# A change to a kernel

A Trainium2 kernel in raw Bass. Each change is traced through the code before it is run; then its result is given, and at the end why.

## The inputs

From the reference program:

~~~python
kernel_name = 'mk_adj_ffn_d1_adj_r2_e9e28b'
~~~

The reference program's inputs, by name, type and shape:

~~~text
x: float32 [4096, 128]
adj: int32 [4096, 4096]
L0_gnn_weight: float32 [256, 128]
L0_gnn_bias: float32 [128]
L0_ffn_Wr: float32 [128, 8]
L0_ffn_br: float32 [8]
L0_ffn_W1: float32 [8, 128, 256]
L0_ffn_b1: float32 [8, 256]
L0_ffn_W2: float32 [8, 256, 128]
L0_ffn_b2: float32 [8, 128]
L0_ffn_gamma: float32 [128]
L0_ffn_beta: float32 [128]
~~~

## The kernel

This version passes the check below. Parts that the changes do not touch are left out, as marked.

~~~python
import math
from contextlib import ExitStack
import concourse.bass as bass
from concourse import mybir
from concourse.alu_op_type import AluOpType as ALU
F32 = mybir.dt.float32
F32R = mybir.dt.float32r
F16 = mybir.dt.float16
I32 = mybir.dt.int32
U32 = mybir.dt.uint32
ACT = mybir.ActivationFunctionType
AX = mybir.AxisListType
def gnn_moe_kernel(nc, x, adj, gnn_weight, gnn_bias, Wr, br, W1, b1, W2, b2, gamma, beta, out):
    P = 128
    Q, L = 4, 32
    N, D = x.shape
    E, _, F = W1.shape
    T = N // P
    QS = N // Q
    NB = T // 2
    BR = QS // NB
    SPLIT = 4096.0
    EPS = 1e-5
    CAPACITY = float(math.ceil(N * 1.25 / E))
    TOPK = 2
    NC = F // P
    HC = TOPK * NC
    TC = 4
    NF = T // TC
    FW = TC * P
    LAST = NB - 1
    PEEL = 5
    with ExitStack() as ctx:
        def sb(name, shape, dt=F32):
            return ctx.enter_context(nc.sbuf_tensor(name, shape, dt))
        def sem(name):
            return ctx.enter_context(nc.semaphore(name))
# ... lines 38 to 43 left out
        x_res = sb("x_res", [P, T, D])
        xs = sb("xs", [P, T, D])
        xn_hi = sb("xn_hi", [P, T * P], F32R)
# ... lines 47 to 49 left out
        b1_rows = sb("b1_rows", [E * NC, P])
        b1_all = sb("b1_all", [P, E * NC])
# ... lines 52 to 54 left out
        br_all = sb("br_all", [P, E])
        gamma_all = sb("gamma_all", [P, D])
        beta_all = sb("beta_all", [P, D])
        ident = sb("ident", [P, P])
        ident16 = sb("ident16", [P, P], F16)
        lane_mask = sb("lane_mask", [P, L])
        split_const = sb("split_const", [P, P])
        neg_half = sb("neg_half", [P, 8])
        eps_const = sb("eps_const", [P, TC])
        bn6 = sb("bn6", [P, T, 6])
        mv1 = sb("mv1", [P, T, 2])
        rstd1 = sb("rstd1", [P, T])
        bn6b = sb("bn6b", [P, 2, 6])
        x2_stage = [sb(f"x2_stage{s}", [P, 2, D]) for s in range(2)]
        xn_stage = [sb(f"xn_stage{s}", [P, 2, D]) for s in range(2)]
# ... lines 70 to 72 left out
        rdeg = [sb(f"rdeg{s}", [P, 2]) for s in range(2)]
        agg_sb = sb("agg_sb", [P, 2 * P])
        xs_t = sb("xs_t", [P, 2 * P])
        col_sum = sb("col_sum", [P, NB])
        route = sb("route", [P, 24, E])
        top_idx = sb("top_idx", [P, 8], U32)
        b1_sel = sb("b1_sel", [P, TOPK, NC])
# ... lines 80 to 84 left out
        hid = [[free3[:, (s * HC + k) * FW:(s * HC + k + 1) * FW] for k in range(HC)] for s in range(2)]
        w1_all = free[:, 0:E * F]
        w2_all = free[:, E * F:E * F + E * NC * D].rearrange("p (k d) -> p k d", k=E * NC)
        b2_all = free[:, E * F + E * NC * D:E * F + E * NC * D + E * D]
        free1 = adj_raw[1][:, :, :, :].rearrange("p k e s -> p (k e s)").bitcast(F32)
        def slots(n):
            return [free1[:, (n + s) * FW:(n + s + 1) * FW].rearrange("p (t d) -> p t d", t=TC) for s in range(2)]
        skip, ysum, centred, result = slots(0), slots(2), slots(4), slots(6)
        bn6c = [sb(f"bn6c{s}", [P, TC, 6]) for s in range(2)]
        mv3 = [sb(f"mv3_{s}", [P, TC, 2]) for s in range(2)]
        var3 = [sb(f"var3_{s}", [P, TC]) for s in range(2)]
        rstd3 = [sb(f"rstd3_{s}", [P, TC]) for s in range(2)]
        bank = [ctx.enter_context(nc.psum_tensor(f"bank{i}", [P, 512], F32)) for i in range(8)]
        p_agg = [bank[0], bank[1]]
        p_xst, p_nb, p_self, p_deg = bank[2], bank[4], bank[5], bank[5][:, 2 * P:2 * P + 2]
        p_xnt = [bank[3][:, 0:2 * P], bank[6][:, 0:2 * P]]
        p_logit = bank[7]
        x_in = sem("x_in")
        weights_in = sem("weights_in")
        eps_set = sem("eps_set")
        late_in = sem("late_in")
        xn2_kept = sem("xn2_kept")
        adj_in = [[sem(f"adj_in{s}_{k}") for k in range(Q)] for s in range(2)]
        consts_done = sem("consts_done")
# ... lines 109 to 126 left out
        bn2_done = sem("bn2_done")
# ... lines 128 to 130 left out
        norm2_done = sem("norm2_done")
        xnt_done = sem("xnt_done")
        xnt_copied = sem("xnt_copied")
        xn_lo_done = sem("xn_lo_done")
        w1_ready = sem("w1_ready")
        b1_ready = sem("b1_ready")
        beta_added = sem("beta_added")
        chain = sem("chain")
        wr_scaled = sem("wr_scaled")
        b1_turned = sem("b1_turned")
        logits_done = sem("logits_done")
        exp_asked = sem("exp_asked")
# ... lines 143 to 146 left out
        y_mm_done = sem("y_mm_done")
        skip_done = sem("skip_done")
        ysum_done = sem("ysum_done")
        bn3_done = sem("bn3_done")
        stats3_done = sem("stats3_done")
        var3_done = sem("var3_done")
        rstd3_done = sem("rstd3_done")
        centred_done = sem("centred_done")
        result_done = sem("result_done")
        stored = [sem(f"stored{s}") for s in range(2)]
        x_q = x.rearrange("(q b a) f -> q a b f", q=Q, b=T, a=L)
        out_q = out.rearrange("(q b a) f -> q a b f", q=Q, b=T, a=L)
        adj_v = adj.rearrange("(k n c e) (q s) -> n k e q c s", k=Q, n=NB, c=L, e=2, q=Q)
        block = ctx.enter_context(nc.Block())
        def live(b):
            return not isinstance(b, int) or 0 <= b < NB
        @block.sync
        def _(sp):
            for q in range(2):
                sp.dma_start(x_res[32 * q:32 * q + 32, :, :], x_q[q]).then_inc(x_in, 16)
            def load_adj(b, s, k):
                if not isinstance(b, int) or b >= 2:
                    sp.wait_ge(cast_done, 8 * b - 14 + 2 * k)
                for e in range(2):
                    sp.dma_start(adj_raw[s][:, k, e, :], adj_v[b, k, e]).then_inc(adj_in[s][k], 16)
            for b in range(2):
                for k in range(Q):
                    load_adj(b, b, k)
            with sp.Fori(2, NB - 1, 2) as b0:
                for s in range(2):
                    for k in range(Q):
                        load_adj(b0 + s, s, k)
            sp.wait_ge(cast_done, 8 * LAST)
            sp.dma_start(w1_all.rearrange("d (e f) -> d e f", e=E), W1.rearrange("e d f -> d e f"))\
              .then_inc(late_in, 16)
            sp.dma_start(w2_all, W2.rearrange("e (c f) d -> f (e c) d", c=NC)).then_inc(late_in, 16)
            sp.dma_start(b2_all, b2.rearrange("e d -> (e d)").partition_broadcast(P)).then_inc(late_in, 16)
            for f in range(NF):
                sp.wait_ge(result_done, TC * (f + 1))
                for q in range(Q):
                    sp.dma_start(out_q[q][:, TC * f:TC * f + TC, :], result[f % 2][32 * q:32 * q + 32, :, :])\
                      .then_inc(stored[f % 2], 16)
            for s in range(2):
                sp.wait_ge(stored[s], 16 * Q * NF // 2)
        @block.scalar
        def _(act):
            for q in range(2, Q):
                act.dma_start(x_res[32 * q:32 * q + 32, :, :], x_q[q]).then_inc(x_in, 16)
            for g in range(4):
                act.wait_ge(norm1_done, 8 * (g + 1))
                act.activation(xs_parts[:, 8 * g:8 * g + 8, 0, :], xs[:, 8 * g:8 * g + 8, :], ACT.Copy)\
                   .then_inc(high_done, 1)
            def cast(s, k, e):
                act.activation(adj_pair[:, k, :, e], adj_raw[s][:, k, e, :], ACT.Copy,
                               accum_out=deg_part[s][:, k, e:e + 1]).then_inc(cast_done, 1)
            def keep_high(b, s):
                act.wait_ge(xnt_done, b + 1)
                act.activation(xn_hi[:, bass.ds(b * 2 * P, 2 * P)], p_xnt[s], ACT.Copy,
                               accum_out=col_sum[:, bass.ds(b, 1)]).then_inc(xnt_copied, 1)
            def copies(g, s):
                if live(g):
                    act.wait_ge(xst_done, g + 1)
                    if not isinstance(g, int) or g >= 1:
                        act.wait_ge(self_done, g)
                    act.activation(xs_t[:, :], p_xst[:, 0:2 * P], ACT.Copy).then_inc(xst_copied, 1)
                if live(g - 1):
                    b = g - 1
                    act.wait_ge(agg_done, b + 1)
                    if not isinstance(b, int) or b >= 1:
                        act.wait_ge(nb_done, b)
                    act.activation(agg_sb[:, :].rearrange("p (h k a) -> p k h a", h=2, k=Q),
                                   p_agg[1 - s][:, 0:2 * P]
                                   .rearrange("p (k h a) -> p k h a", k=Q, h=2), ACT.Copy).then_inc(agg_copied, 1)
            def step(g, s):
                if live(g):
                    if not isinstance(g, int) or g >= 2:
                        act.wait_ge(spread_done, 2 * g - 2)
                    for k in range(Q):
                        act.wait_ge(adj_in[s][k], 16 * (g - s) + 32)
                        if not isinstance(g, int) or g >= 1:
                            act.wait_ge(turned, 4 * g - 3 + k)
                        cast(s, k, 0)
                        cast(s, k, 1)
                        if isinstance(g, int) and g == LAST and k == 2:
                            copies(g, s)
                if not isinstance(g, int) or g != LAST:
                    copies(g, s)
                if live(g - 4):
                    keep_high(g - 4, s)
# ... lines 236 to 238 left out
                for j in range(2):
                    step(g0 + j, (PEEL + j) % 2)
            step(LAST, LAST % 2)
            for b in range(NB - 4, NB - 2):
                keep_high(b, b % 2)
            copies(NB, NB % 2)
            for b in range(NB - 2, NB):
                keep_high(b, b % 2)
            act.wait_ge(exp_asked, 1)
            act.activation(route[:, 2, :], route[:, 0, :], ACT.Exp, bias=route[:, 1, 0:1],
                           accum_out=route[:, 3, 0:1]).then_inc(exp_done, 1)
            act.wait_ge(exp_asked, 2)
            act.activation(route[:, 10, :], route[:, 8, :], ACT.Exp, bias=route[:, 9, 0:1],
                           accum_out=route[:, 11, 0:1]).then_inc(exp_done, 1)
# ... lines 253 to 270 left out
        def _(pool):
            for dst, src in (
# ... lines 273 to 279 left out
                pool.dma_start(dst, src).then_inc(weights_in, 16)
            pool.memset(ident[:, :], 0.0).then_inc(pool_step, 1)
            pool.memset(neg_half[:, :], -0.5).then_inc(pool_step, 1)
            pool.memset(eps_const[:, :], EPS).then_inc(eps_set, 1)
            pool.memset(split_const[:, :], SPLIT).then_inc(consts_done, 1)
            pool.wait_ge(pool_step, 2)
            pool.affine_select(out=ident[:, :], in_=ident[:, :], compare_op=ALU.not_equal, fill=1.0, base=0,
                               pattern=[[-1, P]], channel_multiplier=1).then_inc(consts_done, 1)
            pool.wait_ge(consts_done, 2)
            pool.tensor_copy(ident16[:, :], ident[:, :]).then_inc(consts_done, 1)
            pool.tensor_tensor(lane_mask[:, :], ident[:, 0:L], ident[:, L:2 * L], ALU.add).then_inc(pool_step, 1)
            for q in range(2, Q):
# ... lines 292 to 305 left out
            def step(g, s):
                if live(g - 3):
                    b = g - 3
                    pool.wait_ge(stats2_done, 2 * b + 2)
                    pool.tensor_tensor(var2[:, :], mv2[1 - s][:, :, 1], eps_const[:, 0:2], ALU.add).then_inc(var2_done, 1)
                    pool.wait_ge(var2_done, b + 1)
                    pool.tensor_tensor(rstd2[1 - s][:, :], var2[:, :], neg_half[:, 0:2], ALU.pow)\
                        .then_inc(rstd2_done, 1)
                if live(g):
                    pool.wait_ge(cast_done, 8 * g + 8)
                    if not isinstance(g, int) or g >= 2:
                        pool.wait_ge(self_done, g - 1)
                    for h in range(2):
                        pool.tensor_tensor(
                            deg_spread[s][:, h, :, :, :],
                            lane_mask[:, 16 * h:16 * h + 16].unsqueeze(1).unsqueeze(3).broadcast_to([P, Q, 16, 2]),
                            deg_part[s][:, :, :].unsqueeze(2).broadcast_to([P, Q, 16, 2]), ALU.mult)\
                            .then_inc(spread_done, 1)
                if live(g - 3):
                    pool.wait_ge(norm2_done, 2 * b + 2)
                    pool.tensor_copy(xs[:, bass.ds(2 * b, 2), :], xn_stage[1 - s][:, :, :]).then_inc(xn2_kept, 1)
                    pool.tensor_tensor(x_res[:, bass.ds(2 * b, 2), :], x2_stage[1 - s][:, :, :], beta_all[:, :].unsqueeze(1).broadcast_to([P, 2, D]), ALU.add)\
                        .then_inc(beta_added, 1)
            pool.wait_ge(weights_in, 16 * 7)
            pool.wait_ge(eps_set, 1)
            pool.wait_ge(low_done, 4)
            for g in range(PEEL):
# ... lines 333 to 339 left out
            def skips(f, s):
                pool.tensor_tensor(skip[s], xs[:, bass.ds(TC * f, TC), :],
                                   b2_sel[:, :].unsqueeze(1).broadcast_to([P, TC, D]), ALU.add)\
                    .then_inc(skip_done, 1)
            def rstds(f, s):
                pool.wait_ge(stats3_done, TC * (f + 1))
                pool.tensor_tensor(var3[s][:, :], mv3[s][:, :, 1], eps_const[:, :], ALU.add).then_inc(var3_done, 1)
                pool.wait_ge(var3_done, f + 1)
                pool.tensor_tensor(rstd3[s][:, :], var3[s][:, :], neg_half[:, 0:TC], ALU.pow)\
                    .then_inc(rstd3_done, 1)
            pool.wait_ge(sel_done, 1)
            pool.wait_ge(xn2_kept, NB)
            skips(0, 0)
            skips(1, 1)
            with pool.Fori(0, NF - 3, 2) as f0:
                for s in range(2):
                    rstds(f0 + s, s)
                    pool.wait_ge(ysum_done, f0 + s + 1)
                    skips(f0 + s + 2, s)
            rstds(NF - 2, 0)
            rstds(NF - 1, 1)
        @block.vector
        def _(dve):
            dve.wait_ge(x_in, 16 * Q)
# ... lines 364 to 382 left out
                              adj_pair[:, k, :, :].rearrange("p s e -> p (s e)").bitcast(U32)).then_inc(turned, 1)
            def self_term(b, s):
                dve.wait_ge(self_done, b + 1)
                if not isinstance(b, int) or b >= 2:
                    dve.wait_ge(beta_added, b - 1)
                dve.scalar_tensor_tensor(x2_stage[s][:, :, :], p_self[:, 0:2 * P].rearrange("p (h d) -> p h d", h=2),
                                         1.0 / SPLIT, x_res[:, bass.ds(2 * b, 2), :], ALU.mult, ALU.add)\
                   .then_inc(self_added, 1)
                dve.reciprocal(rdeg[s][:, :], p_deg[:, 0:2]).then_inc(self_added, 1)
            def residual_and_stats(b, s):
                dve.wait_ge(nb_done, b + 1)
                dve.wait_ge(self_added, 2 * b + 2)
                for h in range(2):
                    xh = x2_stage[s][:, h, :]
                    dve.scalar_tensor_tensor(xh, p_nb[:, h * P:h * P + P], rdeg[s][:, h:h + 1], xh,
                                             ALU.mult, ALU.add).then_inc(x2_done, 1)
                dve.wait_ge(x2_done, 2 * b + 2)
                for h in range(2):
                    dve.bn_stats(bn6b[:, h, :], x2_stage[s][:, h, :]).then_inc(bn2_done, 1)
            def aggregate_stats(s):
                for h in range(2):
                    dve.bn_aggr(mv2[s][:, h, :], bn6b[:, h, :]).then_inc(stats2_done, 1)
            def normalise(b, s):
                dve.wait_ge(rstd2_done, b + 1)
                dve.wait_ge(stats2_done, 2 * b + 2)
                if not isinstance(b, int) or b >= 2:
                    dve.wait_ge(xnt_done, b - 1)
                    dve.wait_ge(xn2_kept, b - 1)
                for h in range(2):
                    dve.tensor_scalar(xn_stage[s][:, h, :],
                                      x2_stage[s][:, h, :],
                                      mv2[s][:, h, 0:1], rstd2[s][:, h:h + 1],
                                      ALU.subtract, ALU.mult).then_inc(norm2_done, 1)
            def low_part(b, s):
                dve.wait_ge(xnt_copied, b + 1)
                cols = bass.ds(b * 2 * P, 2 * P)
                dve.tensor_tensor(xn_lo[:, cols], p_xnt[s], xn_hi[:, cols].bitcast(F32), ALU.subtract)\
                   .then_inc(xn_lo_done, 1)
            def step(g, s):
                if live(g - 3):
                    dve.wait_ge(bn2_done, 2 * g - 4)
                if live(g):
                    if not isinstance(g, int) or g >= 2:
                        dve.wait_ge(agg_done, g - 1)
                    turn(g, s, 0)
                if live(g - 3):
                    aggregate_stats(1 - s)
                if live(g):
                    turn(g, s, 1)
                    turn(g, s, 2)
                if live(g - 3):
                    normalise(g - 3, 1 - s)
                if live(g - 2):
                    residual_and_stats(g - 2, s)
                if live(g):
                    turn(g, s, 3)
                if live(g - 4):
                    low_part(g - 4, s)
                if live(g - 1):
                    self_term(g - 1, 1 - s)
# ... lines 443 to 448 left out
            for b in range(NB - 3, NB):
                s = b % 2
                dve.wait_ge(bn2_done, 2 * b + 2)
                aggregate_stats(s)
                if b == NB - 2:
                    self_term(LAST, LAST % 2)
                    low_part(NB - 4, NB % 2)
                normalise(b, s)
                if b + 1 < NB:
                    if b == NB - 2:
                        low_part(NB - 3, 1 - NB % 2)
                    residual_and_stats(b + 1, 1 - s)
            for b in range(NB - 2, NB):
                low_part(b, b % 2)
            links = [0]
            def link(ins):
                links[0] += 1
                ins.then_inc(chain, 1)
                dve.wait_ge(chain, links[0])
            def row(i, n=E):
                return route[:, i, 0:n]
            dve.wait_ge(weights_in, 16 * 7)
            dve.wait_ge(b1_turned, 1)
            link(dve.tensor_copy(b1_all[:, :], p_logit[:, P:P + E * NC]))
            dve.wait_ge(xnt_copied, NB)
            link(dve.reduce_sum(row(20, 1), col_sum[:, :], AX.X))
            dve.tensor_scalar(row(21), wr[:, :], row(20, 1), 1.0 / (N * SPLIT), ALU.mult, ALU.mult).then_inc(wr_scaled, 1)
            dve.wait_ge(logits_done, 1)
            link(dve.tensor_tensor(row(0), p_logit[:, 0:E], br_all[:, :], ALU.add))
            link(dve.reduce_max(row(17, 1), row(0), AX.X))
            dve.tensor_scalar(row(1, 1), row(17, 1), -1.0, None, ALU.mult).then_inc(exp_asked, 1)
            dve.wait_ge(exp_done, 1)
            link(dve.reciprocal(row(4, 1), row(3, 1)))
            link(dve.tensor_scalar(row(5), row(2), row(4, 1), None, ALU.mult))
            link(dve.tensor_scalar(row(6), row(5), float(N), None, ALU.mult))
            link(dve.reciprocal(row(7), row(6)))
            link(dve.tensor_scalar(row(18), row(7), CAPACITY, 1.0, ALU.mult, ALU.min))
            link(dve.tensor_tensor(row(8), row(5), row(18), ALU.mult))
            link(dve.reduce_max(row(17, 1), row(8), AX.X))
            dve.tensor_scalar(row(9, 1), row(17, 1), -1.0, None, ALU.mult).then_inc(exp_asked, 1)
            dve.wait_ge(exp_done, 2)
            link(dve.reciprocal(row(4, 1), row(11, 1)))
            link(dve.tensor_scalar(row(12), row(10), row(4, 1), None, ALU.mult))
            link(dve.max(row(13), row(12)))
            link(dve.max_index(top_idx[:, :], row(13), row(12)))
            dve.tensor_scalar(row(14, 1), row(13, 1), -1.0, None, ALU.mult).then_inc(exp_asked, 1)
            chosen = [dve.value_load(top_idx[0:1, k:k + 1], min_val=0, max_val=E - 1) for k in range(TOPK)]
            dve.wait_ge(late_in, 48)
            for k in range(TOPK):
                dve.tensor_copy(w1_hi[:, k * F:k * F + F], w1_all[:, bass.ds(chosen[k] * F, F)]).then_inc(w1_ready, 1)
                dve.wait_ge(w1_ready, 2 * k + 1)
                dve.tensor_tensor(w1_lo[:, k * F:k * F + F], w1_all[:, bass.ds(chosen[k] * F, F)],
                                  w1_hi[:, k * F:k * F + F].bitcast(F32), ALU.subtract).then_inc(w1_ready, 1)
# ... lines 502 to 511 left out
                                   ALU.mult))
            dve.scalar_tensor_tensor(b2_sel[:, :], b2_all[:, bass.ds(chosen[1] * D, D)], route[:, 19, 1:2],
                                     b2_sel[:, :], ALU.mult, ALU.add).then_inc(sel_done, 1)
            def add_up(f, s):
                dve.wait_ge(y_mm_done, TC * f + TC)
                dve.wait_ge(skip_done, f + 1)
                dve.tensor_tensor(ysum[s], bank[4 + s][:, :].rearrange("p (t d) -> p t d", t=TC), skip[s],
                                  ALU.add).then_inc(ysum_done, 1)
                dve.wait_ge(ysum_done, f + 1)
                for t in range(TC):
                    dve.bn_stats(bn6c[s][:, t, :], ysum[s][:, t, :]).then_inc(bn3_done, 1)
            def centre(f, s):
                for t in range(TC):
                    dve.bn_aggr(mv3[s][:, t, :], bn6c[s][:, t, :]).then_inc(stats3_done, 1)
                dve.wait_ge(stats3_done, TC * f + TC)
                for t in range(TC):
                    dve.scalar_tensor_tensor(centred[s][:, t, :], ysum[s][:, t, :], mv3[s][:, t, 0:1],
                                             gamma_all[:, :], ALU.subtract, ALU.mult).then_inc(centred_done, 1)
            def emit(f, s):
                dve.wait_ge(rstd3_done, f + 1)
                dve.wait_ge(centred_done, TC * f + TC)
                if not isinstance(f, int) or f >= 2:
                    dve.wait_ge(stored[s], 8 * Q * (f - s))
                for t in range(TC):
                    dve.scalar_tensor_tensor(result[s][:, t, :], centred[s][:, t, :], rstd3[s][:, t:t + 1],
                                             x_res[:, bass.ds(TC * f + t, 1), :].rearrange("p o d -> p (o d)"),
                                             ALU.mult, ALU.add).then_inc(result_done, 1)
            def pipelined(f, s):
                add_up(f, s)
                dve.wait_ge(bn3_done, TC * f + TC)
                emit(f - 1, 1 - s)
                centre(f, s)
            dve.wait_ge(beta_added, NB)
            add_up(0, 0)
            dve.wait_ge(bn3_done, TC)
            centre(0, 0)
            pipelined(1, 1)
            pipelined(2, 0)
            with dve.Fori(3, NF - 2, 2) as f0:
                pipelined(f0, 1)
                pipelined(f0 + 1, 0)
            pipelined(NF - 1, 1)
            emit(NF - 1, 1)
        @block.tensor
        def _(pe):
            pe.wait_ge(weights_in, 16 * 7)
            pe.wait_ge(consts_done, 3)
            pe.transpose(p_logit[:, P:P + E * NC], b1_rows[:, :], ident[0:E * NC, 0:E * NC]).then_inc(b1_turned, 1)
            def aggregate(g, s, tiles, k0=0, k1=Q):
                for b in tiles:
                    if isinstance(g, int) and g == 0 and b % 8 == 0:
                        pe.wait_ge(low_done, b // 8 + 1)
                    for part in range(2):
                        mm = pe.matmul(p_agg[s][:, 2 * L * k0:2 * L * k1].rearrange("p (k r) -> p k r", k=k1 - k0),
                                       xs_parts[:, b, part, :], adj_t[s][:, k0:k1, b, :],
                                       start=(b == 0 and part == 0), stop=(b == T - 1 and part == 1))
                return mm
# ... lines 569 to 577 left out
            def own_part(g, s):
                pe.wait_ge(xst_copied, g + 1)
                if not isinstance(g, int) or g >= 1:
                    pe.wait_ge(self_added, 2 * g)
                for h in range(2):
                    pe.matmul(p_self[:, h * P:h * P + P], xs_t[:, h * P:h * P + P], wg[:, 1, :],
                              start=True, stop=False)
                    pe.matmul(p_self[:, h * P:h * P + P], split_const[0:1, :], bg_row[0:1, :],
                              start=False, stop=True)
                pe.wait_ge(spread_done, 2 * g + 2)
                for h in range(2):
                    mm = pe.matmul(p_deg[:, h:h + 1], deg_spread[s][:, h, :, :, :].rearrange("p k a e -> p (k a e)"),
                                   split_const[:, 0:1], start=True, stop=True)
                mm.then_inc(self_done, 1)
            def neighbour_part(b):
# ... lines 593 to 595 left out
                for h in range(2):
                    mm = pe.matmul(p_nb[:, h * P:h * P + P], agg_sb[:, h * P:h * P + P], wg[:, 0, :],
                                   start=True, stop=True)
                mm.then_inc(nb_done, 1)
            def turn_xn(b, s):
                pe.wait_ge(norm2_done, 2 * b + 2)
                if not isinstance(b, int) or b >= 2:
                    pe.wait_ge(xn_lo_done, b - 1)
                for h in range(2):
                    mm = pe.transpose(p_xnt[s][:, h * P:h * P + P], xn_stage[s][:, h, :], ident[:, :])
                mm.then_inc(xnt_done, 1)
            def step(g, s):
                cut = isinstance(g, int) and LAST - 1 <= g <= LAST
                if live(g):
                    pe.wait_ge(turned, 4 * g + (2 if cut else 4))
                    if not isinstance(g, int) or g >= 2:
                        pe.wait_ge(agg_copied, g - 1)
# ... lines 613 to 620 left out
                if live(g):
                    if cut:
                        pe.wait_ge(turned, 4 * g + 3)
                        aggregate(g, s, range(T), 2, 3)
                    own_part(g, s)
                    if not isinstance(g, int) or g < LAST:
                        turn_xs(g + 1)
                    else:
                        turn_xn(g - 2, s)
                    if cut:
                        pe.wait_ge(turned, 4 * g + 4)
                        aggregate(g, s, range(T), 3, 4).then_inc(agg_done, 1)
# ... lines 633 to 640 left out
                    step(g0 + j, (PEEL + j) % 2)
            for g in range(NB - 3, NB):
                step(g, g % 2)
            turn_xn(NB - 2, NB % 2)
            neighbour_part(LAST)
            turn_xn(LAST, LAST % 2)
            pe.wait_ge(wr_scaled, 1)
            pe.matmul(p_logit[:, 0:E], split_const[:, :], route[:, 21, :], start=True, stop=True).then_inc(logits_done, 1)
            pe.wait_ge(xn_lo_done, NB)
            def hidden(f):
                for k in range(HC):
                    if isinstance(f, int) and f == 0 and k % NC == 0:
                        pe.wait_ge(w1_ready, 2 * (k // NC) + 2)
                    if not isinstance(f, int) or f >= 1:
                        pe.wait_ge(gelu_done, HC * f - HC + k + 1)
                    ks, cols = slice(k * P, k * P + P), bass.ds(f * FW, FW)
                    pe.matmul(bank[k][:, :], w1_hi[:, ks], xn_hi[:, cols], start=True, stop=False)
                    pe.matmul(bank[k][:, :], w1_hi[:, ks], xn_lo[:, cols], start=False, stop=False)
                    pe.matmul(bank[k][:, :], w1_lo[:, ks], xn_hi[:, cols], start=False, stop=True)\
                        .then_inc(hid_mm_done, 1)
            def combine(f, s):
                if not isinstance(f, int) or f >= 2:
                    pe.wait_ge(ysum_done, f - 1)
                pe.wait_ge(gelu_done, HC * f + HC)
                for t in range(TC):
                    for k in range(HC):
                        mm = pe.matmul(bank[4 + s][:, t * P:t * P + P], hid[s][k][:, t * P:t * P + P],
                                       w2_sel[:, k, :], start=(k == 0), stop=(k == HC - 1))
                    mm.then_inc(y_mm_done, 1)
            hidden(0)
            hidden(1)
# ... lines 672 to 683 left out
_INS = ['x', 'adj', 'L0_gnn_weight', 'L0_gnn_bias', 'L0_ffn_Wr', 'L0_ffn_br', 'L0_ffn_W1', 'L0_ffn_b1',
        'L0_ffn_W2', 'L0_ffn_b2', 'L0_ffn_gamma', 'L0_ffn_beta']
_OUTS = [((4096, 128), 'float32')]
def kernel(**inputs):
# ... lines 688 to 693 left out
    for name in _INS:
        a = _np.ascontiguousarray(inputs[name])
        arrays[f"in_{name}_dram"] = a
        args.append(nc.dram_tensor(f"in_{name}_dram", a.shape, _mybir.dt.from_np(a.dtype), kind="ExternalInput").ap())
    for i, (shape, dtype) in enumerate(_OUTS):
        dt = _mybir.dt.from_np(_np.dtype(dtype))
        args.append(nc.dram_tensor(f"out_{i}_dram", shape, dt, kind="ExternalOutput").ap())
# ... lines 701 to 704 left out
~~~

## The check

Each version is built for the chip and then run in the instruction-level simulator with its race detector on. The run must end, and the outputs must be finite and agree with the reference within bounds. A version can fail by a data race, a semaphore race, a deadlock, NaN or inf, wrong values, a read of memory that it has not written, or a refusal by the build. The simulator fills memory that was never written with NaN and refuses most reads of bytes that still belong to an earlier tile.

## Change 1, to the kernel above

~~~diff
--- before.py
+++ after.py
@@ -60,7 +60,8 @@
         lane_mask = sb("lane_mask", [P, L])
         split_const = sb("split_const", [P, P])
         neg_half = sb("neg_half", [P, 8])
-        eps_const = sb("eps_const", [P, TC])
+        eps_const = sb("eps_const", [P, 2])
+        ones_col = sb("ones_col", [P, 1])
         bn6 = sb("bn6", [P, T, 6])
         mv1 = sb("mv1", [P, T, 2])
         rstd1 = sb("rstd1", [P, T])
@@ -73,7 +74,6 @@
         rdeg = [sb(f"rdeg{s}", [P, 2]) for s in range(2)]
         agg_sb = sb("agg_sb", [P, 2 * P])
         xs_t = sb("xs_t", [P, 2 * P])
-        col_sum = sb("col_sum", [P, NB])
         route = sb("route", [P, 24, E])
         top_idx = sb("top_idx", [P, 8], U32)
         b1_sel = sb("b1_sel", [P, TOPK, NC])
@@ -87,21 +87,24 @@
         w2_all = free[:, E * F:E * F + E * NC * D].rearrange("p (k d) -> p k d", k=E * NC)
         b2_all = free[:, E * F + E * NC * D:E * F + E * NC * D + E * D]
         free1 = adj_raw[1][:, :, :, :].rearrange("p k e s -> p (k e s)").bitcast(F32)
-        def slots(n):
-            return [free1[:, (n + s) * FW:(n + s + 1) * FW].rearrange("p (t d) -> p t d", t=TC) for s in range(2)]
-        skip, ysum, centred, result = slots(0), slots(2), slots(4), slots(6)
-        bn6c = [sb(f"bn6c{s}", [P, TC, 6]) for s in range(2)]
-        mv3 = [sb(f"mv3_{s}", [P, TC, 2]) for s in range(2)]
-        var3 = [sb(f"var3_{s}", [P, TC]) for s in range(2)]
-        rstd3 = [sb(f"rstd3_{s}", [P, TC]) for s in range(2)]
+        def slots(n, tiles):
+            return [free1[:, n * FW + s * tiles * D:n * FW + (s + 1) * tiles * D].rearrange("p (t d) -> p t d", t=tiles)
+                    for s in range(2)]
+        skip, ysum, centred, result = slots(0, TC), slots(2, 2), slots(3, 2), slots(4, 2)
+        bn6c = [sb(f"bn6c{h}", [P, 2, 6]) for h in range(2)]
+        mv3 = [sb(f"mv3_{h}", [P, 2, 2]) for h in range(2)]
+        var3 = [sb(f"var3_{h}", [P, 2]) for h in range(2)]
+        rstd3 = [sb(f"rstd3_{h}", [P, 2]) for h in range(2)]
         bank = [ctx.enter_context(nc.psum_tensor(f"bank{i}", [P, 512], F32)) for i in range(8)]
         p_agg = [bank[0], bank[1]]
         p_xst, p_nb, p_self, p_deg = bank[2], bank[4], bank[5], bank[5][:, 2 * P:2 * P + 2]
         p_xnt = [bank[3][:, 0:2 * P], bank[6][:, 0:2 * P]]
-        p_logit = bank[7]
+        p_col, p_logit, p_b1 = bank[7][:, 0:1], bank[7][:, 8:8 + E], bank[7][:, P:P + E * NC]
+        p_y = [[bank[4 + 2 * s + h][:, 0:2 * P] for h in range(2)] for s in range(2)]
         x_in = sem("x_in")
         weights_in = sem("weights_in")
         eps_set = sem("eps_set")
+        ones_set = sem("ones_set")
         late_in = sem("late_in")
         xn2_kept = sem("xn2_kept")
         adj_in = [[sem(f"adj_in{s}_{k}") for k in range(Q)] for s in range(2)]
@@ -136,6 +139,7 @@
         b1_ready = sem("b1_ready")
         beta_added = sem("beta_added")
         chain = sem("chain")
+        col_summed = sem("col_summed")
         wr_scaled = sem("wr_scaled")
         b1_turned = sem("b1_turned")
         logits_done = sem("logits_done")
@@ -153,11 +157,15 @@
         rstd3_done = sem("rstd3_done")
         centred_done = sem("centred_done")
         result_done = sem("result_done")
-        stored = [sem(f"stored{s}") for s in range(2)]
+        stored = [sem(f"stored{h}") for h in range(2)]
         x_q = x.rearrange("(q b a) f -> q a b f", q=Q, b=T, a=L)
-        out_q = out.rearrange("(q b a) f -> q a b f", q=Q, b=T, a=L)
+        out_t = out.rearrange("(q b a) f -> b q a f", q=Q, b=T, a=L)
         adj_v = adj.rearrange("(k n c e) (q s) -> n k e q c s", k=Q, n=NB, c=L, e=2, q=Q)
         block = ctx.enter_context(nc.Block())
+        def x2_of(b, s):
+            return x_res[:, 2 * b:2 * b + 2, :] if isinstance(b, int) and b >= LAST - 1 else x2_stage[s][:, :, :]
+        def xn2_of(b, s):
+            return xs[:, 2 * b:2 * b + 2, :] if isinstance(b, int) and b >= LAST - 3 else xn_stage[s][:, :, :]
         def live(b):
             return not isinstance(b, int) or 0 <= b < NB
         @block.sync
@@ -181,13 +189,13 @@
               .then_inc(late_in, 16)
             sp.dma_start(w2_all, W2.rearrange("e (c f) d -> f (e c) d", c=NC)).then_inc(late_in, 16)
             sp.dma_start(b2_all, b2.rearrange("e d -> (e d)").partition_broadcast(P)).then_inc(late_in, 16)
-            for f in range(NF):
-                sp.wait_ge(result_done, TC * (f + 1))
-                for q in range(Q):
-                    sp.dma_start(out_q[q][:, TC * f:TC * f + TC, :], result[f % 2][32 * q:32 * q + 32, :, :])\
-                      .then_inc(stored[f % 2], 16)
-            for s in range(2):
-                sp.wait_ge(stored[s], 16 * Q * NF // 2)
+            for p in range(2 * NF):
+                h = p % 2
+                sp.wait_ge(result_done, 2 * p + 2)
+                for t in range(2):
+                    sp.dma_start(out_t[2 * p + t], result[h][:, t, :]).then_inc(stored[h], 16)
+            for h in range(2):
+                sp.wait_ge(stored[h], 16 * 2 * NF)
         @block.scalar
         def _(act):
             for q in range(2, Q):
@@ -201,8 +209,8 @@
                                accum_out=deg_part[s][:, k, e:e + 1]).then_inc(cast_done, 1)
             def keep_high(b, s):
                 act.wait_ge(xnt_done, b + 1)
-                act.activation(xn_hi[:, bass.ds(b * 2 * P, 2 * P)], p_xnt[s], ACT.Copy,
-                               accum_out=col_sum[:, bass.ds(b, 1)]).then_inc(xnt_copied, 1)
+                act.activation(xn_hi[:, bass.ds(b * 2 * P, 2 * P)], p_xnt[s], ACT.Copy)\
+                   .then_inc(xnt_copied, 1)
             def copies(g, s):
                 if live(g):
                     act.wait_ge(xst_done, g + 1)
@@ -239,10 +247,9 @@
                 for j in range(2):
                     step(g0 + j, (PEEL + j) % 2)
             step(LAST, LAST % 2)
-            for b in range(NB - 4, NB - 2):
-                keep_high(b, b % 2)
+            keep_high(NB - 4, NB % 2)
             copies(NB, NB % 2)
-            for b in range(NB - 2, NB):
+            for b in range(NB - 3, NB):
                 keep_high(b, b % 2)
             act.wait_ge(exp_asked, 1)
             act.activation(route[:, 2, :], route[:, 0, :], ACT.Exp, bias=route[:, 1, 0:1],
@@ -281,6 +288,7 @@
             pool.memset(ident[:, :], 0.0).then_inc(pool_step, 1)
             pool.memset(neg_half[:, :], -0.5).then_inc(pool_step, 1)
             pool.memset(eps_const[:, :], EPS).then_inc(eps_set, 1)
+            pool.memset(ones_col[:, :], 1.0).then_inc(ones_set, 1)
             pool.memset(split_const[:, :], SPLIT).then_inc(consts_done, 1)
             pool.wait_ge(pool_step, 2)
             pool.affine_select(out=ident[:, :], in_=ident[:, :], compare_op=ALU.not_equal, fill=1.0, base=0,
@@ -323,9 +331,11 @@
                             .then_inc(spread_done, 1)
                 if live(g - 3):
                     pool.wait_ge(norm2_done, 2 * b + 2)
-                    pool.tensor_copy(xs[:, bass.ds(2 * b, 2), :], xn_stage[1 - s][:, :, :]).then_inc(xn2_kept, 1)
-                    pool.tensor_tensor(x_res[:, bass.ds(2 * b, 2), :], x2_stage[1 - s][:, :, :], beta_all[:, :].unsqueeze(1).broadcast_to([P, 2, D]), ALU.add)\
+                    pool.tensor_tensor(x_res[:, bass.ds(2 * b, 2), :], x2_of(b, 1 - s),
+                                       beta_all[:, :].unsqueeze(1).broadcast_to([P, 2, D]), ALU.add)\
                         .then_inc(beta_added, 1)
+                    if not isinstance(b, int) or b < LAST - 3:
+                        pool.tensor_copy(xs[:, bass.ds(2 * b, 2), :], xn_stage[1 - s][:, :, :]).then_inc(xn2_kept, 1)
             pool.wait_ge(weights_in, 16 * 7)
             pool.wait_ge(eps_set, 1)
             pool.wait_ge(low_done, 4)
@@ -341,23 +351,25 @@
                 pool.tensor_tensor(skip[s], xs[:, bass.ds(TC * f, TC), :],
                                    b2_sel[:, :].unsqueeze(1).broadcast_to([P, TC, D]), ALU.add)\
                     .then_inc(skip_done, 1)
-            def rstds(f, s):
-                pool.wait_ge(stats3_done, TC * (f + 1))
-                pool.tensor_tensor(var3[s][:, :], mv3[s][:, :, 1], eps_const[:, :], ALU.add).then_inc(var3_done, 1)
-                pool.wait_ge(var3_done, f + 1)
-                pool.tensor_tensor(rstd3[s][:, :], var3[s][:, :], neg_half[:, 0:TC], ALU.pow)\
+            def rstds(p, h):
+                pool.wait_ge(stats3_done, 2 * p + 2)
+                pool.tensor_tensor(var3[h][:, :], mv3[h][:, :, 1], eps_const[:, :], ALU.add).then_inc(var3_done, 1)
+                pool.wait_ge(var3_done, p + 1)
+                pool.tensor_tensor(rstd3[h][:, :], var3[h][:, :], neg_half[:, 0:2], ALU.pow)\
                     .then_inc(rstd3_done, 1)
             pool.wait_ge(sel_done, 1)
-            pool.wait_ge(xn2_kept, NB)
+            pool.wait_ge(xn2_kept, LAST - 3)
+            pool.wait_ge(norm2_done, 2 * NB)
             skips(0, 0)
             skips(1, 1)
             with pool.Fori(0, NF - 3, 2) as f0:
                 for s in range(2):
-                    rstds(f0 + s, s)
-                    pool.wait_ge(ysum_done, f0 + s + 1)
+                    for h in range(2):
+                        rstds((f0 + s) * 2 + h, h)
+                    pool.wait_ge(ysum_done, (f0 + s) * 2 + 2)
                     skips(f0 + s + 2, s)
-            rstds(NF - 2, 0)
-            rstds(NF - 1, 1)
+            for p in range(2 * NF - 4, 2 * NF):
+                rstds(p, p % 2)
         @block.vector
         def _(dve):
             dve.wait_ge(x_in, 16 * Q)
@@ -383,9 +395,9 @@
                               adj_pair[:, k, :, :].rearrange("p s e -> p (s e)").bitcast(U32)).then_inc(turned, 1)
             def self_term(b, s):
                 dve.wait_ge(self_done, b + 1)
-                if not isinstance(b, int) or b >= 2:
+                if not isinstance(b, int) or 2 <= b < LAST - 1:
                     dve.wait_ge(beta_added, b - 1)
-                dve.scalar_tensor_tensor(x2_stage[s][:, :, :], p_self[:, 0:2 * P].rearrange("p (h d) -> p h d", h=2),
+                dve.scalar_tensor_tensor(x2_of(b, s), p_self[:, 0:2 * P].rearrange("p (h d) -> p h d", h=2),
                                          1.0 / SPLIT, x_res[:, bass.ds(2 * b, 2), :], ALU.mult, ALU.add)\
                    .then_inc(self_added, 1)
                 dve.reciprocal(rdeg[s][:, :], p_deg[:, 0:2]).then_inc(self_added, 1)
@@ -393,24 +405,23 @@
                 dve.wait_ge(nb_done, b + 1)
                 dve.wait_ge(self_added, 2 * b + 2)
                 for h in range(2):
-                    xh = x2_stage[s][:, h, :]
+                    xh = x2_of(b, s)[:, h, :]
                     dve.scalar_tensor_tensor(xh, p_nb[:, h * P:h * P + P], rdeg[s][:, h:h + 1], xh,
                                              ALU.mult, ALU.add).then_inc(x2_done, 1)
                 dve.wait_ge(x2_done, 2 * b + 2)
                 for h in range(2):
-                    dve.bn_stats(bn6b[:, h, :], x2_stage[s][:, h, :]).then_inc(bn2_done, 1)
+                    dve.bn_stats(bn6b[:, h, :], x2_of(b, s)[:, h, :]).then_inc(bn2_done, 1)
             def aggregate_stats(s):
                 for h in range(2):
                     dve.bn_aggr(mv2[s][:, h, :], bn6b[:, h, :]).then_inc(stats2_done, 1)
             def normalise(b, s):
                 dve.wait_ge(rstd2_done, b + 1)
                 dve.wait_ge(stats2_done, 2 * b + 2)
-                if not isinstance(b, int) or b >= 2:
+                if not isinstance(b, int) or 2 <= b < LAST - 3:
                     dve.wait_ge(xnt_done, b - 1)
                     dve.wait_ge(xn2_kept, b - 1)
                 for h in range(2):
-                    dve.tensor_scalar(xn_stage[s][:, h, :],
-                                      x2_stage[s][:, h, :],
+                    dve.tensor_scalar(xn2_of(b, s)[:, h, :], x2_of(b, s)[:, h, :],
                                       mv2[s][:, h, 0:1], rstd2[s][:, h:h + 1],
                                       ALU.subtract, ALU.mult).then_inc(norm2_done, 1)
             def low_part(b, s):
@@ -450,16 +461,16 @@
                 s = b % 2
                 dve.wait_ge(bn2_done, 2 * b + 2)
                 aggregate_stats(s)
-                if b == NB - 2:
+                if b + 1 == LAST:
                     self_term(LAST, LAST % 2)
+                    normalise(b, s)
                     low_part(NB - 4, NB % 2)
-                normalise(b, s)
-                if b + 1 < NB:
-                    if b == NB - 2:
-                        low_part(NB - 3, 1 - NB % 2)
+                    residual_and_stats(LAST, LAST % 2)
+                elif b + 1 < LAST:
                     residual_and_stats(b + 1, 1 - s)
-            for b in range(NB - 2, NB):
-                low_part(b, b % 2)
+                    normalise(b, s)
+                else:
+                    normalise(b, s)
             links = [0]
             def link(ins):
                 links[0] += 1
@@ -469,20 +480,21 @@
                 return route[:, i, 0:n]
             dve.wait_ge(weights_in, 16 * 7)
             dve.wait_ge(b1_turned, 1)
-            link(dve.tensor_copy(b1_all[:, :], p_logit[:, P:P + E * NC]))
-            dve.wait_ge(xnt_copied, NB)
-            link(dve.reduce_sum(row(20, 1), col_sum[:, :], AX.X))
+            dve.wait_ge(col_summed, 1)
+            link(dve.tensor_copy(row(20, 1), p_col))
             dve.tensor_scalar(row(21), wr[:, :], row(20, 1), 1.0 / (N * SPLIT), ALU.mult, ALU.mult).then_inc(wr_scaled, 1)
+            link(dve.tensor_copy(b1_all[:, :], p_b1))
+            for b in range(NB - 3, NB):
+                low_part(b, b % 2)
             dve.wait_ge(logits_done, 1)
-            link(dve.tensor_tensor(row(0), p_logit[:, 0:E], br_all[:, :], ALU.add))
+            link(dve.tensor_tensor(row(0), p_logit, br_all[:, :], ALU.add))
             link(dve.reduce_max(row(17, 1), row(0), AX.X))
             dve.tensor_scalar(row(1, 1), row(17, 1), -1.0, None, ALU.mult).then_inc(exp_asked, 1)
             dve.wait_ge(exp_done, 1)
             link(dve.reciprocal(row(4, 1), row(3, 1)))
             link(dve.tensor_scalar(row(5), row(2), row(4, 1), None, ALU.mult))
-            link(dve.tensor_scalar(row(6), row(5), float(N), None, ALU.mult))
-            link(dve.reciprocal(row(7), row(6)))
-            link(dve.tensor_scalar(row(18), row(7), CAPACITY, 1.0, ALU.mult, ALU.min))
+            link(dve.reciprocal(row(7), row(5)))
+            link(dve.tensor_scalar(row(18), row(7), CAPACITY / N, 1.0, ALU.mult, ALU.min))
             link(dve.tensor_tensor(row(8), row(5), row(18), ALU.mult))
             link(dve.reduce_max(row(17, 1), row(8), AX.X))
             dve.tensor_scalar(row(9, 1), row(17, 1), -1.0, None, ALU.mult).then_inc(exp_asked, 1)
@@ -492,9 +504,10 @@
             link(dve.max(row(13), row(12)))
             link(dve.max_index(top_idx[:, :], row(13), row(12)))
             dve.tensor_scalar(row(14, 1), row(13, 1), -1.0, None, ALU.mult).then_inc(exp_asked, 1)
-            chosen = [dve.value_load(top_idx[0:1, k:k + 1], min_val=0, max_val=E - 1) for k in range(TOPK)]
             dve.wait_ge(late_in, 48)
+            chosen = []
             for k in range(TOPK):
+                chosen.append(dve.value_load(top_idx[0:1, k:k + 1], min_val=0, max_val=E - 1))
                 dve.tensor_copy(w1_hi[:, k * F:k * F + F], w1_all[:, bass.ds(chosen[k] * F, F)]).then_inc(w1_ready, 1)
                 dve.wait_ge(w1_ready, 2 * k + 1)
                 dve.tensor_tensor(w1_lo[:, k * F:k * F + F], w1_all[:, bass.ds(chosen[k] * F, F)],
@@ -512,51 +525,53 @@
                                    ALU.mult))
             dve.scalar_tensor_tensor(b2_sel[:, :], b2_all[:, bass.ds(chosen[1] * D, D)], route[:, 19, 1:2],
                                      b2_sel[:, :], ALU.mult, ALU.add).then_inc(sel_done, 1)
-            def add_up(f, s):
-                dve.wait_ge(y_mm_done, TC * f + TC)
+            def add_up(f, s, h):
+                dve.wait_ge(y_mm_done, f * TC + 2 * h + 2)
                 dve.wait_ge(skip_done, f + 1)
-                dve.tensor_tensor(ysum[s], bank[4 + s][:, :].rearrange("p (t d) -> p t d", t=TC), skip[s],
+                dve.tensor_tensor(ysum[h], p_y[s][h].rearrange("p (t d) -> p t d", t=2), skip[s][:, 2 * h:2 * h + 2, :],
                                   ALU.add).then_inc(ysum_done, 1)
-                dve.wait_ge(ysum_done, f + 1)
-                for t in range(TC):
-                    dve.bn_stats(bn6c[s][:, t, :], ysum[s][:, t, :]).then_inc(bn3_done, 1)
-            def centre(f, s):
-                for t in range(TC):
-                    dve.bn_aggr(mv3[s][:, t, :], bn6c[s][:, t, :]).then_inc(stats3_done, 1)
-                dve.wait_ge(stats3_done, TC * f + TC)
-                for t in range(TC):
-                    dve.scalar_tensor_tensor(centred[s][:, t, :], ysum[s][:, t, :], mv3[s][:, t, 0:1],
+                dve.wait_ge(ysum_done, f * 2 + h + 1)
+                for t in range(2):
+                    dve.bn_stats(bn6c[h][:, t, :], ysum[h][:, t, :]).then_inc(bn3_done, 1)
+            def centre(f, h):
+                for t in range(2):
+                    dve.bn_aggr(mv3[h][:, t, :], bn6c[h][:, t, :]).then_inc(stats3_done, 1)
+                dve.wait_ge(stats3_done, f * 4 + 2 * h + 2)
+                for t in range(2):
+                    dve.scalar_tensor_tensor(centred[h][:, t, :], ysum[h][:, t, :], mv3[h][:, t, 0:1],
                                              gamma_all[:, :], ALU.subtract, ALU.mult).then_inc(centred_done, 1)
-            def emit(f, s):
-                dve.wait_ge(rstd3_done, f + 1)
-                dve.wait_ge(centred_done, TC * f + TC)
-                if not isinstance(f, int) or f >= 2:
-                    dve.wait_ge(stored[s], 8 * Q * (f - s))
-                for t in range(TC):
-                    dve.scalar_tensor_tensor(result[s][:, t, :], centred[s][:, t, :], rstd3[s][:, t:t + 1],
-                                             x_res[:, bass.ds(TC * f + t, 1), :].rearrange("p o d -> p (o d)"),
+            def emit(f, h):
+                dve.wait_ge(rstd3_done, f * 2 + h + 1)
+                dve.wait_ge(centred_done, f * 4 + 2 * h + 2)
+                if not isinstance(f, int) or f >= 1:
+                    dve.wait_ge(stored[h], f * 32)
+                for t in range(2):
+                    dve.scalar_tensor_tensor(result[h][:, t, :], centred[h][:, t, :], rstd3[h][:, t:t + 1],
+                                             x_res[:, bass.ds(f * TC + (2 * h + t), 1), :].rearrange("p o d -> p (o d)"),
                                              ALU.mult, ALU.add).then_inc(result_done, 1)
-            def pipelined(f, s):
-                add_up(f, s)
-                dve.wait_ge(bn3_done, TC * f + TC)
-                emit(f - 1, 1 - s)
-                centre(f, s)
+            def pipelined(f, s, h):
+                add_up(f, s, h)
+                dve.wait_ge(bn3_done, f * 4 + 2 * h + 2)
+                if h == 1:
+                    emit(f, 0)
+                elif not isinstance(f, int) or f >= 1:
+                    emit(f - 1, 1)
+                centre(f, h)
             dve.wait_ge(beta_added, NB)
-            add_up(0, 0)
-            dve.wait_ge(bn3_done, TC)
-            centre(0, 0)
-            pipelined(1, 1)
-            pipelined(2, 0)
-            with dve.Fori(3, NF - 2, 2) as f0:
-                pipelined(f0, 1)
-                pipelined(f0 + 1, 0)
-            pipelined(NF - 1, 1)
+            for f in range(2):
+                for h in range(2):
+                    pipelined(f, f, h)
+            with dve.Fori(2, NF - 1, 2) as f0:
+                for s in range(2):
+                    for h in range(2):
+                        pipelined(f0 + s, s, h)
             emit(NF - 1, 1)
         @block.tensor
         def _(pe):
             pe.wait_ge(weights_in, 16 * 7)
             pe.wait_ge(consts_done, 3)
-            pe.transpose(p_logit[:, P:P + E * NC], b1_rows[:, :], ident[0:E * NC, 0:E * NC]).then_inc(b1_turned, 1)
+            pe.wait_ge(ones_set, 1)
+            pe.transpose(p_b1, b1_rows[:, :], ident[0:E * NC, 0:E * NC]).then_inc(b1_turned, 1)
             def aggregate(g, s, tiles, k0=0, k1=Q):
                 for b in tiles:
                     if isinstance(g, int) and g == 0 and b % 8 == 0:
@@ -601,8 +616,14 @@
                 pe.wait_ge(norm2_done, 2 * b + 2)
                 if not isinstance(b, int) or b >= 2:
                     pe.wait_ge(xn_lo_done, b - 1)
-                for h in range(2):
-                    mm = pe.transpose(p_xnt[s][:, h * P:h * P + P], xn_stage[s][:, h, :], ident[:, :])
+                first, last = (isinstance(b, int) and b == i for i in (0, LAST))
+                for h in range(2):
+                    mm = pe.matmul(p_col, xn2_of(b, s)[:, h, :], ones_col[:, :], start=(first and h == 0),
+                                   stop=(last and h == 1))
+                if last:
+                    mm.then_inc(col_summed, 1)
+                for h in range(2):
+                    mm = pe.transpose(p_xnt[s][:, h * P:h * P + P], xn2_of(b, s)[:, h, :], ident[:, :])
                 mm.then_inc(xnt_done, 1)
             def step(g, s):
                 cut = isinstance(g, int) and LAST - 1 <= g <= LAST
@@ -622,11 +643,9 @@
                     if cut:
                         pe.wait_ge(turned, 4 * g + 3)
                         aggregate(g, s, range(T), 2, 3)
-                    own_part(g, s)
                     if not isinstance(g, int) or g < LAST:
+                        own_part(g, s)
                         turn_xs(g + 1)
-                    else:
-                        turn_xn(g - 2, s)
                     if cut:
                         pe.wait_ge(turned, 4 * g + 4)
                         aggregate(g, s, range(T), 3, 4).then_inc(agg_done, 1)
@@ -641,11 +660,12 @@
                     step(g0 + j, (PEEL + j) % 2)
             for g in range(NB - 3, NB):
                 step(g, g % 2)
-            turn_xn(NB - 2, NB % 2)
+            own_part(LAST, LAST % 2)
             neighbour_part(LAST)
-            turn_xn(LAST, LAST % 2)
+            for b in range(NB - 3, NB):
+                turn_xn(b, b % 2)
             pe.wait_ge(wr_scaled, 1)
-            pe.matmul(p_logit[:, 0:E], split_const[:, :], route[:, 21, :], start=True, stop=True).then_inc(logits_done, 1)
+            pe.matmul(p_logit, split_const[:, :], route[:, 21, :], start=True, stop=True).then_inc(logits_done, 1)
             pe.wait_ge(xn_lo_done, NB)
             def hidden(f):
                 for k in range(HC):
@@ -660,11 +680,11 @@
                         .then_inc(hid_mm_done, 1)
             def combine(f, s):
                 if not isinstance(f, int) or f >= 2:
-                    pe.wait_ge(ysum_done, f - 1)
+                    pe.wait_ge(ysum_done, f * 2 - 2)
                 pe.wait_ge(gelu_done, HC * f + HC)
                 for t in range(TC):
                     for k in range(HC):
-                        mm = pe.matmul(bank[4 + s][:, t * P:t * P + P], hid[s][k][:, t * P:t * P + P],
+                        mm = pe.matmul(p_y[s][t // 2][:, t % 2 * P:t % 2 * P + P], hid[s][k][:, t * P:t * P + P],
                                        w2_sel[:, k, :], start=(k == 0), stop=(k == HC - 1))
                     mm.then_inc(y_mm_done, 1)
             hidden(0)
~~~

### Trace

1. Hunks in order.
 - Constants: `eps_const` shrinks to [P, 2], `ones_col` [P, 1] is new, and `col_sum` goes.
 - Late buffers: `ysum`, `centred`, `result`, `bn6c`, `mv3`, `var3`, `rstd3` become two-tile halves.
 - PSUM: `p_col`, `p_logit`, `p_b1` are carved from bank 7, and `p_y` spans banks 4 to 7.
 - Semaphores: `ones_set`, `col_summed`; `stored` is now per half.
 - `x2_of` puts blocks 14 and 15 in `x_res`; `xn2_of` puts blocks 12 to 15 in `xs`.
 - Sync stores pairs of tiles through `out_t`.
 - Scalar: `keep_high` drops `accum_out`, and its tail is reordered.
 - Pool: memset of `ones_col`, in-place beta add, no copy for b >= 12, per-half `rstds`.
 - Vector: fewer waits in `self_term` and `normalise`, new tail order, `low_part` calls moved, router shortened, late phase per half.
 - Tensor: `turn_xn` adds column-sum matmuls, `own_part(LAST)` moves out of `step`, three `turn_xn` calls move to the tail, and `combine` writes `p_y`.

2. Sizes. The output is (4096, 128), so N=4096, T=32, NB=16, LAST=15, NF=8. `free1` slots: `skip` takes 0 to 2 FW, `ysum` 2 to 3, `centred` 3 to 4, `result` 4 to 5. These do not overlap, and they use less than the former 8 FW. The [P, 1] addition is outweighed by the removed [P, 16] and the halved buffers, so no space sum is needed.

3. New operand `ones_col`: `pool.memset(ones_col[:, :], 1.0).then_inc(ones_set, 1)` writes it, and `pe.wait_ge(ones_set, 1)` precedes PE's first use. For `pe.matmul(p_col, xn2_of(b, s)[:, h, :], ones_col[:, :], ...)` the stationary is [128, 128] and the moving operand is [128, 1], giving [128, 1] per feature, as `wr` needs. These operands are SBUF and the output is PSUM, which is legal.

4. Does the long accumulation in bank 7 lose its sum? The Trainium skill's PSUM page says a `first_mm` clears the written bits over the whole bank for the quadrants it writes. The b1 transpose comes before block 0, and the next bank 7 matmul, `p_logit`, follows `pe.wait_ge(wr_scaled, 1)`, hence after the sum was read. With b=0, h=0 alone starting the group, the other 31 matmuls add. The sum survives.

5. In-place blocks. Blocks 14 and 15 go through `x_res`: `self_term` reads and writes the same tiles, and pool adds beta only after `pool.wait_ge(norm2_done, 2 * b + 2)`, which follows normalise's reading. The dropped `beta_added` wait guarded `x2_stage`, which these blocks no longer use. For `xs`, blocks 12 to 15 are overwritten by `normalise(b)`, which waits `rstd2_done`; that chain runs back through `self_done`, fed by `xs_t` of that block. The inside of `turn_xs` is left out, so its exact operand is not judged here.

6. Tail on vector, by hand. The static step at g=15 runs `normalise(12)`, `residual_and_stats(13)`, `low_part(11)`, `self_term(14)`. The old tail ran `low_part` for 12, 13, 14, 15, so the preceding steps account for 0 to 11, that is `xn_lo_done` = 12. New tail:
 - b=13: `aggregate_stats(13)`, `residual_and_stats(14)`, `normalise(13)`.
 - b=14: aggregate, `self_term(15)`, `normalise(14)`, `low_part(12)`, giving `xn_lo_done` = 13, then `residual_and_stats(15)`.
 - b=15: aggregate, `normalise(15)`.
 No further `low_part` occurs here. Then come `dve.wait_ge(weights_in, 16 * 7)`, `dve.wait_ge(b1_turned, 1)` and `dve.wait_ge(col_summed, 1)`. Only afterwards does `for b in range(NB - 3, NB): low_part(b, b % 2)` run blocks 13, 14, 15.

7. Does the tail reach that point? `self_term(15)` waits `self_done` 16, from `own_part(LAST)`; that waits `self_added` 30, given by `self_term(14)`. `low_part(12)` waits `xnt_copied` 13, from `keep_high(12)`, which precedes `copies(NB)`. The earlier `turn_xn(12)` lies in the omitted part of PE's step; the removed `turn_xn(g - 2, s)` line was block 13 and the tail now starts at 13, so 12 belongs to the steps. `residual_and_stats(15)` waits `nb_done` 16, from `neighbour_part(LAST)`, after `copies(NB)`. No cycle shows up to here.

8. PE then runs `for b in range(NB - 3, NB): turn_xn(b, b % 2)`. Each begins with `pe.wait_ge(norm2_done, 2 * b + 2)` and `pe.wait_ge(xn_lo_done, b - 1)`:
 - b=13 needs 12: met by `low_part(11)`.
 - b=14 needs 13: met by `low_part(12)`.
 - b=15 needs 14: this requires `low_part(13)`.
 The wait precedes the column-sum matmuls in the same call, and `mm.then_inc(col_summed, 1)` occurs only for `last`, b=15.

9. Can anything else raise either count? `col_summed` is incremented only in `turn_xn(LAST)`. `xn_lo_done` is incremented only in `low_part`, on vector. Vector stands at `col_summed` >= 1 with `xn_lo_done` = 13; PE stands at `xn_lo_done` >= 14 with `col_summed` = 0. The queues take waits in program order, so neither side can pass. The old code had no such ring: `low_part(13)` ran before `residual_and_stats(15)`, and the router waited for `xnt_copied` after all the low parts.

10. Rest, briefly. `wr_scaled` fires before `link(dve.tensor_copy(b1_all[:, :], p_b1))`, so PE's `p_logit` write to bank 7 and vector's read of bank 7 have no order between them. The PSUM page calls two engines on one bank and quadrant a collision even at disjoint columns. That would be a second fault, but it lies behind the stuck wait. Store counts: `emit(f, h)` for f >= 1 waits 32f, and each earlier f adds two stores of 16, so they agree. `combine(f)` waits `ysum_done` 2f-2, which is both halves of f-2: consistent.

11. Weighing: the ring between `col_summed` and `xn_lo_done` holds on every schedule and is met before the bank 7 overlap can occur. The forecast is that vector waits for the last column sum, PE waits for `low_part(13)`, and the run stops without end.

Verdict before the run: it deadlocks (chance of passing: 2 in 100).

### Result

The version deadlocked.

~~~text
DeadlockException: Deadlock detected!
simulate(): machine quiescent with 33 timeline(s) still parked — deadlock:
  core 0 I-1336: parked on SemWait { wait: SyncWait { sync_type: semaphore, id: 145, ant_name: Some("col_summed"), wait_mode: sem_ge_imm, wait_value: Some(1), wait_reg: None }, receive_overhead_ns: 7 }
  core 0 I-192: parked on SemWait { wait: SyncWait { sync_type: semaphore, id: 162, ant_name: Some("result_done"), wait_mode: sem_ge_imm, wait_value: Some(2), wait_reg: None }, receive_overhead_ns: 0 }
  core 0 I-2973: parked on SemWait { wait: SyncWait { sync_type: semaphore, id: 140, ant_name: Some("xn_lo_done"), wait_mode: sem_ge_imm, wait_value: Some(14), wait_reg: None }, receive_overhead_ns: 29 }
[cut]
~~~

## Trying a fix

Steps 8 and 9 found this. I-1336 is vector parked on `col_summed` >= 1. I-2973 is PE parked on `xn_lo_done` >= 14 inside `turn_xn(LAST)`; vector has reached 13. `low_part(13)` has to precede vector's wait. The sync wait on `result_done` >= 2 follows; the rest is cut.

~~~diff
--- before.py
+++ after.py
@@ -481,9 +481,10 @@
             dve.wait_ge(weights_in, 16 * 7)
             dve.wait_ge(b1_turned, 1)
+            low_part(NB - 3, 1 - NB % 2)
             dve.wait_ge(col_summed, 1)
             link(dve.tensor_copy(row(20, 1), p_col))
+            link(dve.tensor_copy(b1_all[:, :], p_b1))
             dve.tensor_scalar(row(21), wr[:, :], row(20, 1), 1.0 / (N * SPLIT), ALU.mult, ALU.mult).then_inc(wr_scaled, 1)
-            link(dve.tensor_copy(b1_all[:, :], p_b1))
-            for b in range(NB - 3, NB):
+            for b in range(NB - 2, NB):
                 low_part(b, b % 2)
             dve.wait_ge(logits_done, 1)
~~~

`low_part(13)` needs `xnt_copied` 14, from `turn_xn(13)` and `keep_high(13)`, neither of which needs the column sum. It raises `xn_lo_done` to 14, so `turn_xn(LAST)` can run. Only blocks 14 and 15 stay later, keeping the total at 16. Moving the `p_b1` copy before `wr_scaled` also closes the bank 7 overlap of step 10. The remaining risk is an unseen fault in the in-place blocks or the late halves, which never ran before. Chance of passing: 85 in 100.

The patched version passed the check.

The run confirms that the ring is gone; the patched version was not run on a chip. The patch cures it and gives up two placements of the change: block 13's low part behind the router's first links, and the `p_b1` copy behind `wr_scaled`. "has to precede" holds only while PE's `xn_lo_done` wait stands before the sums. "the bank 7 overlap of step 10" was not in the failing version; moving `low_part(13)` alone would open it. "which never ran before" is false of the in-place blocks: vector had issued `normalise(15)`.

## Why change 1 failed

The deciding rule comes from the code: each engine's program meets its wait before the line that would release the other. Before the change the column sum came from `accum_out` in `keep_high`, and vector issued all its `low_part` calls before the router's wait for `xnt_copied` 16, so the router's wait for the sum did not stand ahead of them. A chip would hang too: the Trainium skill's page on debugging hangs names an unsatisfiable set of semaphore waits as a cause (not run).

The trace in hindsight. The forecast was right; steps 8 and 9 decided it. Step 10 is false: "have no order between them". In the failing version PE reaches the `p_logit` matmul only after `turn_xn(LAST)`, whose wait needs `low_part(13)`; vector issues that after the `chain` wait that ends `link(dve.tensor_copy(b1_all[:, :], p_b1))`. The copy is therefore complete first. Step 11's "the bank 7 overlap can occur" falls with it. The patched version takes `low_part(13)` out of that order, but puts the copy and its `chain` wait ahead of `wr_scaled`, which orders the two again. Step 1's "three `turn_xn` calls move to the tail" is also false: only block 13's call moves there, since the old tail already held `turn_xn(NB - 2, NB % 2)` and `turn_xn(LAST, LAST % 2)`; step 7 has this right. Step 6's count of 12 and step 7's place for `turn_xn(12)` rest on left-out step lines; the parked value 14 is consistent with them.

To carry over. When a wait for a new result stands ahead of other work on one engine, check whether the producer's program meets a wait that depends on that work, directly or through another engine, before it reaches the increment; here a buffer-reuse wait stood in front of matmuls that did not need it.
